# A change to a kernel

A Trainium2 kernel in raw Bass. Each change is traced through the code before it is run; then its result is given, and at the end why.

## The inputs

From the reference program:

~~~python
kernel_name = 'mk_prb_d1_jaxref_r8_7be27f'
_drawn_inputs = setup_inputs
def setup_inputs(seed: int=0):
    np.random.seed(seed)
    _w = jnp.asarray
    def _L0_attn_setup():
        import jax, jax.numpy as jnp
        import numpy as np
        N, L, D_IN, H, HD, D_OUT = (4, 256, 128, 16, 64, 128)
        DIM = H * HD
        key = jax.random.key(seed)
        ks = jax.random.split(key, 5)
        s_in = 1.0 / np.sqrt(D_IN)
        s_d = 1.0 / np.sqrt(DIM)
        return {'data': jax.random.normal(ks[0], (N, L, D_IN), jnp.float32), 'W_qkv': jax.random.uniform(ks[1], (D_IN, 3 * DIM), jnp.float32, -s_in, s_in), 'b_qkv': jax.random.uniform(ks[2], (3 * DIM,), jnp.float32, -s_in, s_in), 'W_out': jax.random.uniform(ks[3], (DIM, D_OUT), jnp.float32, -s_d, s_d), 'b_out': jax.random.uniform(ks[4], (D_OUT,), jnp.float32, -s_d, s_d)}
    _L0_attn_in = _L0_attn_setup()
    def _L0_ffn_setup():
        import jax, jax.numpy as jnp
        import numpy as np
        from jax import lax
        T, B, I, M, O = (32, 64, 128, 128, 128)
        def _xavier(key, shape):
            fan_out, fan_in = shape
            limit = float(np.sqrt(6.0 / (fan_in + fan_out)))
            return jax.random.uniform(key, shape, jnp.float32, -limit, limit)
        key = jax.random.key(seed)
        ks = jax.random.split(key, 9)
        x = jax.random.normal(ks[0], (T, B, I), jnp.float32)
        return {'x': x, 'wf': _xavier(ks[1], (M, I)), 'uf': _xavier(ks[2], (M, M)), 'bf': jnp.zeros((M,), jnp.float32), 'wi': _xavier(ks[3], (M, I)), 'ui': _xavier(ks[4], (M, M)), 'bi': jnp.zeros((M,), jnp.float32), 'wc': _xavier(ks[5], (M, I)), 'uc': _xavier(ks[6], (M, M)), 'bc': jnp.zeros((M,), jnp.float32), 'wo': _xavier(ks[7], (O, I)), 'uo': _xavier(ks[8], (O, M)), 'bo': jnp.zeros((O,), jnp.float32), 'in_c': jnp.zeros((M,), jnp.float32)}
    _L0_ffn_in = _L0_ffn_setup()
    _d = {'L0_attn_data': _L0_attn_in['data'], 'L0_attn_W_qkv': _L0_attn_in['W_qkv'], 'L0_attn_b_qkv': _L0_attn_in['b_qkv'], 'L0_attn_W_out': _L0_attn_in['W_out'], 'L0_attn_b_out': _L0_attn_in['b_out'], 'L0_ffn_wf': _L0_ffn_in['wf'], 'L0_ffn_uf': _L0_ffn_in['uf'], 'L0_ffn_bf': _L0_ffn_in['bf'], 'L0_ffn_wi': _L0_ffn_in['wi'], 'L0_ffn_ui': _L0_ffn_in['ui'], 'L0_ffn_bi': _L0_ffn_in['bi'], 'L0_ffn_wc': _L0_ffn_in['wc'], 'L0_ffn_uc': _L0_ffn_in['uc'], 'L0_ffn_bc': _L0_ffn_in['bc'], 'L0_ffn_wo': _L0_ffn_in['wo'], 'L0_ffn_uo': _L0_ffn_in['uo'], 'L0_ffn_bo': _L0_ffn_in['bo'], 'L0_ffn_in_c': _L0_ffn_in['in_c']}
    _x0 = _d['L0_attn_data']
    _d['L0_attn_data'] = jax.random.normal(jax.random.fold_in(jax.random.key(seed), 1), (8, 512, 128), dtype=_x0.dtype)
    del _x0
    return _d
def setup_inputs(seed=0):
    import zlib
    import numpy as np
    out = dict(_drawn_inputs(seed))
    spreads = {'L0_ffn_bf': (0.0, 0.736),
     'L0_ffn_bi': (0.0, 0.698),
     'L0_ffn_bc': (0.0, 0.1),
     'L0_ffn_bo': (0.0, 0.1),
     'L0_ffn_in_c': (0.0, 0.8)}
    factors = {'L0_attn_W_qkv': 3.775, 'L0_attn_b_out': 3.666}
    for name, (base, spread) in spreads.items():
        noise = np.random.default_rng([zlib.crc32(name.encode()), seed]).standard_normal(out[name].shape)
        drawn = base * np.exp(spread * noise) if base else spread * noise
        out[name] = jnp.asarray(drawn.astype(out[name].dtype))
    for name, factor in factors.items():
        out[name] = (out[name] * factor).astype(out[name].dtype)
    return out
~~~

## The kernel

This version passes the check below. Parts that the changes do not touch are left out, as marked.

~~~python
import concourse.bass as bass
from concourse import mybir
from contextlib import ExitStack
def build_block(nc, data, W_qkv, b_qkv, W_out, b_out, wf, uf, bf, wi, ui, bi, wc, uc, bc, wo, uo, bo, in_c, out):
    f32 = mybir.dt.float32
    f32r = mybir.dt.float32r
    ALU = mybir.AluOpType
    ACT = mybir.ActivationFunctionType
    AX = mybir.AxisListType
    P = 128
    N, L, D = data.shape
    DIM = W_qkv.shape[1] // 3
    PAIRS = DIM // P
    HD = P // 2
    TB = L // P
# ... lines 16 to 18 left out
    BIASES = 3 * PAIRS + 6
    B_V, B_OUT, B_F, B_I, B_C, B_O, IN_C = 2 * PAIRS, 3 * PAIRS, 25, 26, 27, 28, 29
    OWN = [slice(0, HD), slice(HD, P)]
    OTHER = [slice(HD, P), slice(0, HD)]
    AUX = [slice(HD, HD + 1), slice(0, 1)]
    data_t = data.rearrange("n (b p) d -> p n b d", p=P)
    out_t = out.rearrange("n (b p) d -> p n b d", p=P)
    Wo_v = W_out.rearrange("(c p) d -> p c d", p=P)
    ctx = ExitStack()
    with ctx:
        def sb(name, shape, dt=f32):
            return ctx.enter_context(nc.sbuf_tensor(name, shape, dt))
        def sem(name):
# ... lines 32 to 38 stand in the diff
        probs = sb("probs", [P, 2, 2, TB, L])
        XH = sb("XH", [P, N, L], f32r)
        XL = sb("XL", [P, N, L], f32r)
        WH = sb("WH", [P, 3 * DIM], f32r)
        WL = sb("WL", [P, 3 * DIM], f32r)
        WO = sb("WO", [P, PAIRS, D])
        VALL = sb("VALL", [P, TB, DIM])
        XSH = sb("XSH", [P, L], f32r)
# ... lines 47 to 92 stand in the diff
                                                             sem("bias_fold"), sem("bias_fin"))
        gw_tr, gw_hi, gw_lo = sem("gw_tr"), sem("gw_hi"), sem("gw_lo")
        bn_part, bn_done, std_done, rstd_done, xn_done, xt_done, xh_done, xl_done = (
# ... lines 96 to 110 stand in the diff
            sem("rd_done"), sem("out_done"))
        sum_part, sum_done, norm_done = sem("sum_part"), sem("sum_done"), sem("norm_done")
        d_dup = [sem("d_dup0"), sem("d_dup1")]
# ... lines 114 to 120 stand in the diff
        def dmas(n, s, each):
            return (4 * n + s // 2 + 1) * (16 * each)
        def batches(eng, step):
            step(0, True, False)
            with eng.Fori(1, N - 1) as n:
                step(n, False, False)
            step(N - 1, False, True)
# ... lines 128 to 150 stand in the diff
                sp.dma_start(XSL[:, :].bitcast(f32), XL[:, n, :].bitcast(f32)).then_inc(d_xs, 16)
            def duplicate_q(n, s):
                t = 8 * n + s
                sp.wait_ge(q_hi, 2 * t + 2)
                sp.sem_inc(passed_sp, 1)
                for h in range(2):
                    sp.dma_start(QB[OTHER[h], s % 4, h, :].bitcast(f32), QB[OWN[h], s % 4, h, :].bitcast(f32)).then_inc(d_dup[s % 2], 16)
            def copy_k(n, s):
                t = 8 * n + s
                wait(sp, st_done, 4 * t - 4)
                sp.sem_inc(passed_sp, 1)
                sp.wait_ge(k_hi, 2 * t + 2)
                sp.sem_inc(passed_sp, 1)
                for h in range(2):
                    sp.dma_start(KC[OWN[h], s % 2, h, :].bitcast(f32), KA[OWN[h], s % 4, h, :].bitcast(f32)).then_inc(d_kc[s % 2], 16)
# ... lines 166 to 181 left out
            def step(n, first, last):
                for s in range(PAIRS):
                    t = 8 * n + s
                    if not (last and s == 7):
                        copy_k(n, s + 1)
                    sp.wait_ge(v_evac, 8 * n + (4 if s < 4 else 8))
                    sp.sem_inc(passed_sp, 1)
                    wait(sp, pv_done, t - 1)
# ... lines 190 to 201 stand in the diff
                        stage_x(n + 1)
                    if not (last and s >= 6):
                        duplicate_q(n, s + 2)
# ... lines 205 to 215 stand in the diff
            pool.wait_ge(id0, 1)
            nc.gpsimd.affine_select(out=ident[:, :], in_=ident[:, :], compare_op=ALU.not_equal, fill=1.0, base=0,
                                    pattern=[[-1, P]], channel_multiplier=1).then_inc(id1, 1)
# ... lines 219 to 221 left out
            for h in range(2):
                nc.gpsimd.memset(KC[OTHER[h], :, h, :].bitcast(f32), 0.0).then_inc(pads_set, 1)
                pool.wait_ge(pads_set, 3 * h + 1)
                nc.gpsimd.memset(QC[OTHER[h], :, h, :].bitcast(f32), 0.0).then_inc(pads_set, 1)
# ... lines 226 to 228 left out
            pool.wait_ge(wh_done, 1)
            nc.gpsimd.tensor_tensor(WL[:, :], W_raw, WH[:, :], ALU.subtract).then_inc(wl_done, 1)
            def normalise(n, s):
# ... lines 232 to 240 stand in the diff
                wait(pool, den_done, t)
                e = probs[:, s % 2, :, :, :]
                nc.gpsimd.tensor_tensor(PSUMK[:, :, :], e[:, :, 0, :], e[:, :, 1, :], ALU.add).then_inc(sum_part, 1)
                pool.wait_ge(sum_part, 2 * t + 1)
                nc.gpsimd.tensor_tensor(PSUMK[:, :, :], PSUMK[:, :, :], e[:, :, 2, :], ALU.add).then_inc(sum_part, 1)
                pool.wait_ge(sum_part, 2 * t + 2)
                nc.gpsimd.tensor_tensor(PSUMK[:, :, :], PSUMK[:, :, :], e[:, :, 3, :], ALU.add).then_inc(sum_done, 1)
            def step(n, first, last):
                for s in range(PAIRS):
                    if not (first and s < 2):
                        normalise(n - int(s < 2), (s - 2) % PAIRS)
                    if not (first and s == 0):
                        sum_blocks(n - int(s < 1), (s - 1) % PAIRS)
            batches(pool, step)
# ... lines 255 to 258 left out
        def _(act):
            act.wait_ge(bias_tr, 1)
            nc.scalar.copy(bcol[:, 0:BIASES], misc[:, 0:BIASES]).then_inc(bias_col, 1)
            with act.Fori(0, N // 2) as m:
                for k in range(2):
# ... lines 264 to 266 left out
                    nc.scalar.activation(std[:, k, :], mv[:, k, :, 1], ACT.Sqrt, bias=epst[:, :]).then_inc(std_done, 1)
                for k in range(2):
                    n = 2 * m + k
                    act.wait_ge(xt_done, n + 1)
                    nc.scalar.copy(XH[:, n, :], st[:, k, 0, :]).then_inc(xh_done, 1)
            for k in range(2):
                act.wait_ge(gw_tr, k + 1)
                nc.scalar.mul(gwH[:, 4 * k:4 * k + 4, :], mx[:, k, :].rearrange("p (w m) -> p w m", m=P),
# ... lines 275 to 311 stand in the diff
                act.wait_ge(q_evac, t + 1)
                for h in range(2):
# ... lines 314 to 322 stand in the diff
                wait(act, d_vs[1], staged[1])
                nc.scalar.copy(VALL[:, tb, half * L:(half + 1) * L], misc[:, :]).then_inc(v_evac, 1)
# ... lines 325 to 335 stand in the diff
                wait(act, pv_done, t - 1)
                wait(act, sum_done, t - 1)
# ... lines 338 to 390 stand in the diff
                    dve.wait_ge(std_done, n + 1)
                    nc.vector.reciprocal(rstd[:, k, :], std[:, k, :]).then_inc(rstd_done, 1)
                    dve.wait_ge(rstd_done, n + 1)
                    for b in range(TB):
                        nc.vector.tensor_scalar(xn[:, k, b, :], x_all[:, n, b, :], mv[:, k, b, 0:1],
                                                rstd[:, k, b:b + 1], ALU.subtract, ALU.mult).then_inc(xn_done, 1)
                for k in range(2):
# ... lines 398 to 403 stand in the diff
                                               mx[:, k, :].rearrange("p (w m) -> p w m", m=P), 0.5 if k else 1.0,
                                               gwH[:, 4 * k:4 * k + 4, :], ALU.mult, ALU.subtract).then_inc(gw_lo, 1)
            dve.wait_ge(bias_col, 1)
# ... lines 407 to 438 stand in the diff
                for h in range(2):
                    dve.wait_ge(q_hi, 2 * t + h + 1)
                    nc.vector.tensor_tensor(QC[OWN[h], s % 2, h, :], Q32[OWN[h], s % 2, :], QB[OWN[h], s % 4, h, :],
                                            ALU.subtract).then_inc(q_lo, 1)
            def maxima(n, s, js):
                t = 8 * n + s
                for j in js:
                    if j == 0:
                        wait(dve, tm_done, t)
                    dve.wait_ge(mx_done, 8 * t + j + 1)
                    nc.vector.tensor_reduce(NM[:, j // 4, j % 4:j % 4 + 1], mx[:, j % 2, :], AX.X, ALU.max,
                                            negate=True).then_inc(red_done, 1)
            def turn_max(n, s):
                t = 8 * n + s
                dve.wait_ge(red_done, 8 * t + 8)
                wait(dve, d_m[s % 2], 128 * (4 * n + s // 2))
                nc.vector.transpose(TM[:, s % 2, :], NM[:, :, :].rearrange("p h c -> p (h c)")).then_inc(tm_done, 1)
# ... lines 456 to 476 stand in the diff
            lo_q(0, 0)
            maxima(0, 0, range(8))
# ... lines 479 to 497 stand in the diff
            def product(dst, terms):
                for i, (stationary, moving) in enumerate(terms):
                    last = nc.tensor.matmul(dst, stationary, moving, start=(i == 0), stop=(i == len(terms) - 1))
                return last
            pe.wait_ge(id1, 1)
            pe.wait_ge(ld_b, 16 * 7)
            nc.tensor.transpose(misc[:, 0:BIASES], brow[0:BIASES, :], ident[0:BIASES, 0:BIASES]).then_inc(bias_tr, 1)
            with pe.Fori(0, N // 2) as m:
                for k in range(2):
                    n = 2 * m + k
                    pe.wait_ge(xn_done, 4 * n + 4)
                    for b in range(TB):
                        last = nc.tensor.transpose(st[:, k, 0, b * P:(b + 1) * P], xn[:, k, b, :], ident[:, :])
                    last.then_inc(xt_done, 1)
            pe.wait_ge(ld_w, 16 * 8)
            for k in range(2):
                for i in range(4):
                    last = nc.tensor.transpose(mx[:, k, i * P:(i + 1) * P], w_raw[:, 4 * k + i, :], ident[:, :])
                last.then_inc(gw_tr, 1)
            pe.wait_ge(ld_wo, 16)
            pe.wait_ge(bias_col, 1)
            for c in range(PAIRS):
# ... lines 520 to 556 stand in the diff
                product(misc[:, :], [(WH[:, c], XH[:, nn, :]), (WL[:, c], XH[:, nn, :]),
                                     (WH[:, c], XL[:, nn, :])]).then_inc(done, 1)
            def project_v(half, tb):
                c = slice(2 * DIM + half * L, 2 * DIM + (half + 1) * L)
                b = slice(tb * P, (tb + 1) * P)
                product(misc[:, :], [(XSH[:, b], WH[:, c]), (XSL[:, b], WH[:, c]),
                                     (XSH[:, b], WL[:, c])]).then_inc(v_done, 1)
            def scores_for_max(n, s, js):
                t = 8 * n + s
                for j in js:
                    h, b = j // 4, j % 4
                    if j == 0:
                        pe.wait_ge(d_dup[s % 2], dmas(n, s, 2))
                        pe.wait_ge(k_lo, 2 * t + 2)
                    wait(pe, red_done, 8 * t + j - 1)
                    nc.tensor.matmul(mx[:, j % 2, :], QB[:, s % 4, h, b * P:(b + 1) * P], KA[:, s % 4, h, :],
                                     start=True, stop=True).then_inc(mx_done, 1)
            def scores(n, s, u):
# ... lines 575 to 581 left out
                for i in range(2):
# ... lines 583 to 585 left out
                    last = nc.tensor.matmul(st[:, h, i, :], KC[:, s % 2, h, b], QC[:, s % 2, h, :], start=False,
                                            stop=True)
                last.then_inc(st_done, 1)
            def values(n, s, kb):
                t = 8 * n + s
                if kb == 0:
                    pe.wait_ge(exp_done, 4 * t + 4)
                    pe.wait_ge(d_vs[s % 2], dmas(n, s, 1))
                    wait(pe, pv_evac, t)
                for h in range(2):
                    last = nc.tensor.matmul(pv[OWN[h], :], VS[:, s % 2, kb, h * HD:(h + 1) * HD],
                                            probs[:, s % 2, h, kb, :], start=(kb == 0), stop=(kb == TB - 1))
                if kb == TB - 1:
                    last.then_inc(pv_done, 1)
            def sums(n, s):
                t = 8 * n + s
                pe.wait_ge(sum_done, t + 1)
                for h in range(2):
                    last = nc.tensor.matmul(misc[OWN[h], :], ones[:, :], PSUMK[:, h, :], start=True, stop=True)
                last.then_inc(den_done, 1)
            def project_out():
                product(misc[:, :], [(WO[:, c, :], AT[:, c, :]) for c in range(PAIRS)]).then_inc(o_done, 1)
            def turn_out(n):
                pe.wait_ge(o_evac, n + 1)
# ... lines 610 to 616 stand in the diff
            for tb in range(TB):
                wait(pe, v_evac, tb)
# ... lines 619 to 625 stand in the diff
            scores_for_max(0, 0, range(8))
            pe.wait_ge(ones_set, 1)
            pe.wait_ge(pads_set, 6)
            def step(n, first, last):
# ... lines 630 to 681 stand in the diff
            batches(pe, step)
            for kb in range(TB):
                values(N - 1, 7, kb)
# ... lines 685 to 690 stand in the diff
_INS = ['L0_attn_data', 'L0_attn_W_qkv', 'L0_attn_b_qkv', 'L0_attn_W_out', 'L0_attn_b_out', 'L0_ffn_wf', 'L0_ffn_uf',
        'L0_ffn_bf', 'L0_ffn_wi', 'L0_ffn_ui', 'L0_ffn_bi', 'L0_ffn_wc', 'L0_ffn_uc', 'L0_ffn_bc', 'L0_ffn_wo',
# ... lines 693 to 709 left out
~~~

## The check

Each version is built for the chip and then run in the instruction-level simulator with its race detector on. The run must end, and the outputs must be finite and agree with the reference within bounds. A version can fail by a data race, a semaphore race, a deadlock, NaN or inf, wrong values, a read of memory that it has not written, or a refusal by the build. The simulator fills memory that was never written with NaN and refuses most reads of bytes that still belong to an earlier tile. The race detector takes semaphore waits and drains, with what follows from them, as order. Queue order serves between TensorE's matmuls and transposes, except in the row-tile case below; on another engine it does not order a compute instruction's write after an earlier compute instruction's read, whatever the distance. It also counts as data races, when nothing orders them, two engines on one PSUM bank and 32-partition quadrant, reads included; two matmuls from different row tiles of one tiling mode into one bank and quadrant; and two Pool instructions in which different Q7 cores both read or both write the same 16 partitions, the cores being counted from each operand's start partition. A wait on an engine's compute instruction covers its earlier compute instructions. Most reads of SBUF or PSUM bytes last written under another tensor's name are refused, padding included.

## Change 1, to the kernel above

~~~diff
--- before.py
+++ after.py
@@ -32,7 +32,6 @@
             return ctx.enter_context(nc.semaphore(name))
         ident = sb("ident", [P, P])
         ones = sb("ones", [P, HD])
-        brow = sb("brow", [32, P])
         bcol = sb("bcol", [P, 32])
         bhalf = sb("bhalf", [P, 2])
         bfin = sb("bfin", [P, 1])
@@ -47,46 +46,40 @@
         XSL = sb("XSL", [P, L], f32r)
         VS = sb("VS", [P, 2, TB, P])
         Q32 = sb("Q32", [P, 2, L])
-        K32 = sb("K32", [P, L])
         QB = sb("QB", [P, 4, 2, L], f32r)
         KA = sb("KA", [P, 4, 2, L], f32r)
         QC = sb("QC", [P, 2, 2, L], f32r)
         KC = sb("KC", [P, 2, 2, L], f32r)
         PSUMK = sb("PSUMK", [P, 2, L])
-        PVR = sb("PVR", [P, L])
-        DT = sb("DT", [P, L])
         R16 = sb("R16", [P, L // 32])
         RD = sb("RD", [P, L])
         AT = sb("AT", [P, PAIRS, L])
         OT = sb("OT", [P, L])
         RES = sb("RES", [P, TB, D])
-        OUTB = sb("OUTB", [P, TB, D])
+        gwH = sb("gwH", [P, 8, P], f32r)
+        gwL = sb("gwL", [P, 8, P], f32r)
+        DH = sb("DH", [P, L], f32r)
+        DL = sb("DL", [P, L], f32r)
         NM = sb("NM", [P, 2, 32])
         TM = sb("TM", [P, 2, 2 * 32])
-        stats = sb("stats", [P, 2 * TB, 6])
-        mv = sb("mv", [P, 2, TB, 2])
-        rstd = sb("rstd", [P, 2, TB])
-        std = sb("std", [P, 2, TB])
         epst = sb("epst", [P, 1])
         x_all = probs[:, 0, :, :, :].rearrange("p a b l -> p (a b l)").rearrange("p (n b d) -> p n b d", n=N, d=D)
         rest = probs[:, 1, :, :, :].rearrange("p a b l -> p (a b l)")
         W_raw = rest[:, 0:3 * DIM]
         w_raw = rest[:, 3 * DIM:3 * DIM + 8 * P].rearrange("p (w i) -> p w i", w=8)
         xn = AT[:, 0:2, :].rearrange("p a (b d) -> p a b d", d=D)
-        tf, ti, tg = AT[:, 2, :], AT[:, 3, :], AT[:, 4, :]
-        Dst = AT[:, 5, :]
-        Abuf, Bbuf = AT[:, 6, :], AT[:, 7, :]
-        HT = [tf, ti]
-        rsum = VALL[:, :, :].rearrange("p b c -> p (b c)").rearrange("p (n b d) -> p n b d", n=N, d=D)
-        gwH = QB[:, 0, :, :].rearrange("p a (w m) -> p (a w) m", m=P)
-        gwL = KA[:, 0, :, :].rearrange("p a (w m) -> p (a w) m", m=P)
-        DH, DL = QB[:, 1, 0, :], KA[:, 1, 0, :]
+        brow = AT[0:32, 2, 0:P]
+        stats = AT[:, 3, 0:12 * TB].rearrange("p (b c) -> p b c", c=6)
+        mv = AT[:, 3, P:P + 4 * TB].rearrange("p (k b c) -> p k b c", k=2, c=2)
+        std = AT[:, 3, 2 * P:2 * P + 2 * TB].rearrange("p (k b) -> p k b", k=2)
+        rstd = AT[:, 3, 3 * P:3 * P + 2 * TB].rearrange("p (k b) -> p k b", k=2)
+        state, tf, ti, tg = AT[:, 6, :], AT[:, 7, :], OT[:, :], RES[:, :, :].rearrange("p b d -> p (b d)")
         st = ctx.enter_context(nc.psum_tensor("st", [P, 2, 2, L], f32))
         mx = ctx.enter_context(nc.psum_tensor("mx", [P, 2, L], f32))
         pv = ctx.enter_context(nc.psum_tensor("pv", [P, L], f32))
         misc = ctx.enter_context(nc.psum_tensor("misc", [P, L], f32))
-        gate = [[st[:, 0, 0, :], st[:, 0, 1, :], mx[:, 0, :]], [st[:, 1, 0, :], st[:, 1, 1, :], mx[:, 1, :]]]
         passed_sp, passed_dve = sem("passed_sp"), sem("passed_dve")
+        ld_x0 = sem("ld_x0")
         ld_b, ld_x, ld_w, ld_W, ld_wo = sem("ld_b"), sem("ld_x"), sem("ld_w"), sem("ld_W"), sem("ld_wo")
         id0, id1, ones_set, pads_set, eps_set = sem("id0"), sem("id1"), sem("ones_set"), sem("pads_set"), sem("eps_set")
         bias_tr, bias_col, bias_half, bias_fold, bias_fin = (sem("bias_tr"), sem("bias_col"), sem("bias_half"),
@@ -96,15 +89,14 @@
             sem("bn_part"), sem("bn_done"), sem("std_done"), sem("rstd_done"), sem("xn_done"), sem("xt_done"),
             sem("xh_done"), sem("xl_done"))
         wh_done, wl_done = sem("wh_done"), sem("wl_done")
-        state, state_hi, state_lo, gates_done, t_done, ab_done = (
-            sem("state"), sem("state_hi"), sem("state_lo"), sem("gates_done"), sem("t_done"), sem("ab_done"))
-        h_done, ht_done, htr_done, r_done, out_rows = (sem("h_done"), sem("ht_done"), sem("htr_done"), sem("r_done"),
-                                                    sem("out_rows"))
+        state_done, state_hi, state_lo, gate_done, t_done, ab_done, h_done, ht_done = (
+            sem("state_done"), sem("state_hi"), sem("state_lo"), sem("gate_done"), sem("t_done"), sem("ab_done"),
+            sem("h_done"), sem("ht_done"))
         q_done, k_done, v_done, den_done, o_done, tr_done = (
             sem("q_done"), sem("k_done"), sem("v_done"), sem("den_done"), sem("o_done"), sem("tr_done"))
         st_done, mx_done, pv_done = sem("st_done"), sem("mx_done"), sem("pv_done")
-        q_evac, k_evac, v_evac, q_hi, k_hi, exp_done, pv_evac, o_evac = (
-            sem("q_evac"), sem("k_evac"), sem("v_evac"), sem("q_hi"), sem("k_hi"), sem("exp_done"),
+        q_evac, v_evac, q_hi, k_hi, exp_done, pv_evac, o_evac = (
+            sem("q_evac"), sem("v_evac"), sem("q_hi"), sem("k_hi"), sem("exp_done"),
             sem("pv_evac"), sem("o_evac"))
         q_lo, k_lo, red_done, tm_done, den_used, r16_done, rd_done, out_done = (
             sem("q_lo"), sem("k_lo"), sem("red_done"), sem("tm_done"), sem("den_used"), sem("r16_done"),
@@ -114,7 +106,7 @@
         d_kc = [sem("d_kc0"), sem("d_kc1")]
         d_m = [sem("d_m0"), sem("d_m1")]
         d_vs = [sem("d_vs0"), sem("d_vs1")]
-        d_xs, d_res = sem("d_xs"), sem("d_res")
+        d_xs, d_res, out_rows = sem("d_xs"), sem("d_res"), sem("out_rows")
         def wait(eng, s, value):
             if not (isinstance(value, int) and value <= 0):
                 eng.wait_ge(s, value)
@@ -128,23 +120,16 @@
         block = ctx.enter_context(nc.Block())
         @block.sync
         def _(sp):
+            sp.dma_start(x_all[:, 0:2, :, :], data_t[:, 0:2, :, :]).then_inc(ld_x0, 16)
             sp.dma_start(brow[0:3 * PAIRS, :], b_qkv.rearrange("(c r) -> c r", r=P)).then_inc(ld_b, 16)
             for i, v in enumerate((b_out, bf, bi, bc, bo, in_c)):
                 sp.dma_start(brow[B_OUT + i:B_OUT + i + 1, :], v.rearrange("(a r) -> a r", a=1)).then_inc(ld_b, 16)
-            for n in range(0, N, 2):
+            for n in range(2, N, 2):
                 sp.dma_start(x_all[:, n:n + 2, :, :], data_t[:, n:n + 2, :, :]).then_inc(ld_x, 16)
-                sp.wait_ge(ld_x, 8 * n + 16)
-                sp.sem_inc(passed_sp, 1)
+            sp.dma_start(W_raw, W_qkv).then_inc(ld_W, 16)
             for i, w in enumerate((wf, wi, wc, wo, uf, ui, uc, uo)):
                 sp.dma_start(w_raw[:, i, :], w).then_inc(ld_w, 16)
-            sp.dma_start(W_raw, W_qkv).then_inc(ld_W, 16)
             sp.dma_start(WO[:, :, :], Wo_v).then_inc(ld_wo, 16)
-            with sp.Fori(0, N // 2) as m:
-                for k in range(2):
-                    sp.wait_ge(r_done, 2 * m + k + 1)
-                    sp.sem_inc(passed_sp, 1)
-                    sp.dma_start(out_t[:, 2 * m + k, :, :],
-                                 rsum[:, 2 * m + k, :, :]).then_inc(out_rows, 16)
             def stage_x(n):
                 sp.wait_ge(xl_done, N)
                 sp.dma_start(XSH[:, :].bitcast(f32), XH[:, n, :].bitcast(f32)).then_inc(d_xs, 16)
@@ -190,12 +175,15 @@
                     sp.sem_inc(passed_sp, 1)
                     sp.dma_start(VS[:, s % 2, :, :], VALL[:, :, s * P:(s + 1) * P]).then_inc(d_vs[s % 2], 16)
                     if s == 0 and not first:
-                        sp.wait_ge(out_rows, 16 * N)
-                        sp.dma_start(RES[:, :, :], out_t[:, n - 1, :, :]).then_inc(d_res, 16)
+                        sp.wait_ge(state_lo, N + 1)
+                        sp.dma_start(RES[:, :, :], data_t[:, n - 1, :, :]).then_inc(d_res, 16)
                     if s == 3 and not first:
                         sp.wait_ge(out_done, n)
                         sp.sem_inc(passed_sp, 1)
-                        sp.dma_start(out_t[:, n - 1, :, :], OUTB[:, :, :]).then_inc(out_rows, 16)
+                        sp.dma_start(out_t[:, n - 1, :, :], RES[:, :, :]).then_inc(out_rows, 16)
+                    if s == 7 and not first:
+                        sp.wait_ge(out_rows, 16 * n)
+                        sp.sem_inc(passed_sp, 1)
                     if s == 4 and not last:
                         sp.wait_ge(v_done, 8 * n + 8)
                         sp.sem_inc(passed_sp, 1)
@@ -205,11 +193,10 @@
                     if not (last and s == 7):
                         place_max(n, s + 1)
             batches(sp, step)
-            sp.wait_ge(out_done, N - 1)
-            sp.dma_start(RES[:, :, :], out_t[:, N - 1, :, :]).then_inc(d_res, 16)
+            sp.dma_start(RES[:, :, :], data_t[:, N - 1, :, :]).then_inc(d_res, 16)
             sp.wait_ge(out_done, N)
-            sp.dma_start(out_t[:, N - 1, :, :], OUTB[:, :, :]).then_inc(out_rows, 16)
-            sp.wait_ge(out_rows, 16 * 2 * N)
+            sp.dma_start(out_t[:, N - 1, :, :], RES[:, :, :]).then_inc(out_rows, 16)
+            sp.wait_ge(out_rows, 16 * N)
         @block.gpsimd
         def _(pool):
             nc.gpsimd.memset(ident[:, :], 0.0).then_inc(id0, 1)
@@ -232,9 +219,7 @@
                 t = 8 * n + s
                 pool.wait_ge(rd_done, t + 1)
                 pool.wait_ge(pv_evac, t + 1)
-                if s % PAIRS == 0:
-                    wait(pool, o_done, n)
-                nc.gpsimd.tensor_tensor(AT[:, s % PAIRS, :], PVR[:, :], RD[:, :], ALU.mult).then_inc(norm_done, 1)
+                nc.gpsimd.tensor_tensor(AT[:, s % PAIRS, :], AT[:, s % PAIRS, :], RD[:, :], ALU.mult).then_inc(norm_done, 1)
             def sum_blocks(n, s):
                 t = 8 * n + s
                 pool.wait_ge(exp_done, 4 * t + 4)
@@ -275,37 +260,23 @@
                               0.5 if k else 1.0).then_inc(gw_hi, 1)
             act.wait_ge(ld_W, 16)
             nc.scalar.copy(WH[:, :], W_raw).then_inc(wh_done, 1)
-            act.wait_ge(bias_half, 1)
-            with act.Fori(0, N // 2) as m:
-                for k in range(2):
-                    n = 2 * m + k
-                    act.wait_ge(state, n + 1)
-                    nc.scalar.copy(DH, Dst).then_inc(state_hi, 1)
-                    act.wait_ge(gates_done, 3 * n + 1)
-                    nc.scalar.activation(tf, gate[k][0], ACT.Tanh, bias=bhalf[:, 0:1], scale=0.5).then_inc(t_done, 1)
-                    act.wait_ge(gates_done, 3 * n + 2)
-                    nc.scalar.activation(ti, gate[k][1], ACT.Tanh, bias=bhalf[:, 1:2], scale=0.5).then_inc(t_done, 1)
-                    act.wait_ge(gates_done, 3 * n + 3)
-                    nc.scalar.activation(tg, gate[k][2], ACT.Tanh, bias=bcol[:, B_C:B_C + 1]).then_inc(t_done, 1)
-            act.wait_ge(state, N + 1)
-            nc.scalar.copy(DH, Dst).then_inc(state_hi, 1)
-            with act.Fori(0, N // 2) as m:
-                for k in range(2):
-                    n = 2 * m + k
-                    act.wait_ge(h_done, n + 1)
-                    nc.scalar.activation(HT[k], st[:, k, 0, :], ACT.Tanh, bias=bcol[:, B_O:B_O + 1]).then_inc(ht_done, 1)
+            def tanh_gate(s, g):
+                act.wait_ge(gate_done, 3 * s + g + 1)
+                nc.scalar.activation((tf, ti, tg)[g], misc[:, :], ACT.Tanh,
+                                     bias=bcol[:, B_C:B_C + 1] if g == 2 else bhalf[:, g:g + 1],
+                                     scale=1.0 if g == 2 else 0.5).then_inc(t_done, 1)
+            def hi_state(step):
+                act.wait_ge(state_done, step + 1)
+                nc.scalar.copy(DH[:, :], state).then_inc(state_hi, 1)
+            def tanh_h(n):
+                act.wait_ge(h_done, n + 1)
+                nc.scalar.activation(OT[:, :], misc[:, :], ACT.Tanh, bias=bcol[:, B_O:B_O + 1]).then_inc(ht_done, 1)
             def evac_q(n, s):
                 t = 8 * n + s
                 act.wait_ge(q_done, t + 1)
                 wait(act, q_lo, 2 * t - 2)
                 nc.scalar.activation(Q32[:, s % 2, :], misc[:, :], ACT.Identity,
                                      bias=bcol[:, s % PAIRS:s % PAIRS + 1]).then_inc(q_evac, 1)
-            def evac_k(n, s):
-                t = 8 * n + s
-                act.wait_ge(k_done, t + 1)
-                wait(act, k_lo, 2 * t)
-                nc.scalar.activation(K32[:, :], misc[:, :], ACT.Identity,
-                                     bias=bcol[:, PAIRS + s % PAIRS:PAIRS + s % PAIRS + 1]).then_inc(k_evac, 1)
             def hi_q(n, s):
                 t = 8 * n + s
                 wait(act, st_done, 4 * t - 12)
@@ -314,9 +285,10 @@
                     nc.scalar.copy(QB[OWN[h], s % 4, h, :], Q32[OWN[h], s % 2, :]).then_inc(q_hi, 1)
             def hi_k(n, s):
                 t = 8 * n + s
-                act.wait_ge(k_evac, t + 1)
-                for h in range(2):
-                    nc.scalar.copy(KA[OWN[h], s % 4, h, :], K32[OWN[h], :]).then_inc(k_hi, 1)
+                act.wait_ge(k_done, t + 1)
+                for h in range(2):
+                    nc.scalar.activation(KA[OWN[h], s % 4, h, :], misc[OWN[h], :], ACT.Identity,
+                                         bias=bcol[OWN[h], PAIRS + s % PAIRS:PAIRS + s % PAIRS + 1]).then_inc(k_hi, 1)
             def evac_v(group, half, tb, staged):
                 act.wait_ge(v_done, group + 1)
                 wait(act, d_vs[0], staged[0])
@@ -325,11 +297,9 @@
             def evac_pv(n, s):
                 t = 8 * n + s
                 act.wait_ge(pv_done, t + 1)
-                wait(act, norm_done, t)
-                nc.scalar.copy(PVR[:, :], pv[:, :]).then_inc(pv_evac, 1)
-            def evac_o(n):
-                act.wait_ge(o_done, n + 1)
-                nc.scalar.activation(OT[:, :], misc[:, :], ACT.Identity, bias=bfin[:, :]).then_inc(o_evac, 1)
+                if s == 0:
+                    wait(act, o_done, n)
+                nc.scalar.copy(AT[:, s % PAIRS, :], pv[:, :]).then_inc(pv_evac, 1)
             def exps(n, s, u):
                 t = 8 * n + s
                 act.wait_ge(st_done, 4 * t + u + 1)
@@ -338,53 +308,61 @@
                 kb = 2 * (u // 2)
                 nc.scalar.activation(probs[:, s % 2, u % 2, kb:kb + 2, :], st[:, u % 2, :, :], ACT.Exp,
                                      scale=SCALE).then_inc(exp_done, 1)
-            act.wait_ge(bias_fin, 1)
-            act.wait_ge(out_rows, 16 * N)
+            act.wait_ge(bias_half, 1)
+            act.wait_ge(wl_done, 1)
+            act.wait_ge(gw_tr, 2)
+            act.wait_ge(xl_done, N)
             for tb in range(TB):
                 evac_v(tb, 0, tb, (0, 0))
             for s in range(2):
                 evac_q(0, s)
-                evac_k(0, s)
                 hi_q(0, s)
                 hi_k(0, s)
             def step(n, first, last):
                 for s in range(PAIRS):
                     ahead = not (last and s >= 6)
-                    if s == 2 and not first:
-                        evac_o(n - 1)
+                    if first:
+                        hi_state(s)
                     if ahead:
                         evac_q(n, s + 2)
+                    if s == 0 and not first:
+                        tanh_h(n - 1)
+                    if first:
+                        tanh_gate(s, 0)
                     exps(n, s, 0)
                     if ahead:
                         hi_q(n, s + 2)
-                        evac_k(n, s + 2)
+                        hi_k(n, s + 2)
+                    if first:
+                        tanh_gate(s, 1)
                     exps(n, s, 1)
-                    if ahead:
-                        hi_k(n, s + 2)
                     if s < 4:
                         evac_v(4 + 8 * n + s, 1, s, (64 * n, 64 * n))
                     elif not last:
                         evac_v(4 + 8 * n + s, 0, s - 4, (64 * n + 32, 64 * n + 32))
+                    if first:
+                        tanh_gate(s, 2)
                     exps(n, s, 2)
                     if not (first and s == 0):
-                        evac_pv(n, s - 1)
+                        evac_pv(n - int(s < 1), (s - 1) % PAIRS)
                     exps(n, s, 3)
+                if first:
+                    hi_state(N)
             batches(act, step)
             evac_pv(N - 1, 7)
-            evac_o(N - 1)
+            tanh_h(N - 1)
         @block.vector
         def _(dve):
             nc.vector.memset(epst[:, :], EPS).then_inc(eps_set, 1)
-            with dve.Fori(0, N // 2) as m:
+            def layernorm(m):
                 for k in range(2):
                     n = 2 * m + k
-                    if k == 0:
-                        dve.wait_ge(ld_x, 16 * m + 16)
                     for b in range(TB):
                         nc.vector.bn_stats(stats[:, TB * k + b, :], x_all[:, n, b, :]).then_inc(bn_part, 1)
                     for b in range(TB):
                         dve.wait_ge(bn_part, 4 * n + b + 1)
-                        dve.sem_inc(passed_dve, 1)
+                        if not isinstance(m, int):
+                            dve.sem_inc(passed_dve, 1)
                         nc.vector.bn_aggr(mv[:, k, b, :], stats[:, TB * k + b, :]).then_inc(bn_done, 1)
                 for k in range(2):
                     n = 2 * m + k
@@ -398,6 +376,11 @@
                     n = 2 * m + k
                     dve.wait_ge(xh_done, n + 1)
                     nc.vector.tensor_tensor(XL[:, n, :], st[:, k, 0, :], XH[:, n, :], ALU.subtract).then_inc(xl_done, 1)
+            dve.wait_ge(ld_x0, 16)
+            layernorm(0)
+            dve.wait_ge(ld_x, 16 * (N // 2 - 1))
+            with dve.Fori(1, N // 2) as m:
+                layernorm(m)
             for k in range(2):
                 dve.wait_ge(gw_hi, k + 1)
                 nc.vector.scalar_tensor_tensor(gwL[:, 4 * k:4 * k + 4, :],
@@ -407,32 +390,26 @@
             nc.vector.tensor_scalar(bhalf[:, :], bcol[:, B_F:B_F + 2], 0.5, None, ALU.mult).then_inc(bias_half, 1)
             dve.wait_ge(bias_fold, 1)
             nc.vector.tensor_tensor(bfin[:, :], misc[:, 0:1], bcol[:, B_OUT:B_OUT + 1], ALU.add).then_inc(bias_fin, 1)
-            nc.vector.tensor_scalar(Dst, bcol[:, IN_C:IN_C + 1].to_broadcast([P, L]), 2.0, None,
-                                    ALU.mult).then_inc(state, 1)
-            with dve.Fori(0, N) as n:
-                dve.wait_ge(state_hi, n + 1)
-                nc.vector.tensor_tensor(DL, Dst, DH, ALU.subtract).then_inc(state_lo, 1)
-                dve.wait_ge(t_done, 3 * n + 1)
-                nc.vector.scalar_tensor_tensor(Abuf, tf, 1.0, Dst, ALU.add, ALU.mult).then_inc(ab_done, 1)
-                dve.wait_ge(t_done, 3 * n + 3)
-                nc.vector.scalar_tensor_tensor(Bbuf, ti, 1.0, tg, ALU.add, ALU.mult).then_inc(ab_done, 1)
-                dve.wait_ge(ab_done, 2 * n + 2)
-                nc.vector.scalar_tensor_tensor(Dst, Abuf, 0.5, Bbuf, ALU.mult, ALU.add).then_inc(state, 1)
-            dve.wait_ge(state_hi, N + 1)
-            nc.vector.tensor_tensor(DL, Dst, DH, ALU.subtract).then_inc(state_lo, 1)
-            with dve.Fori(0, N // 2) as m:
-                for k in range(2):
-                    n = 2 * m + k
-                    dve.wait_ge(htr_done, n + 1)
-                    nc.vector.tensor_tensor(rsum[:, n, :, :],
-                                            st[:, k, 1, :].rearrange("p (b d) -> p b d", d=D), x_all[:, n, :, :],
-                                            ALU.add).then_inc(r_done, 1)
+            nc.vector.tensor_scalar(state, bcol[:, IN_C:IN_C + 1].to_broadcast([P, L]), 2.0, None,
+                                    ALU.mult).then_inc(state_done, 1)
+            def lo_state(step):
+                dve.wait_ge(state_hi, step + 1)
+                nc.vector.tensor_tensor(DL[:, :], state, DH[:, :], ALU.subtract).then_inc(state_lo, 1)
+            def keep(s):
+                dve.wait_ge(t_done, 3 * s + 1)
+                nc.vector.scalar_tensor_tensor(tf, tf, 1.0, state, ALU.add, ALU.mult).then_inc(ab_done, 1)
+            def update(s):
+                dve.wait_ge(t_done, 3 * s + 3)
+                nc.vector.scalar_tensor_tensor(ti, ti, 1.0, tg, ALU.add, ALU.mult).then_inc(ab_done, 1)
+                dve.wait_ge(ab_done, 2 * s + 2)
+                nc.vector.scalar_tensor_tensor(state, tf, 0.5, ti, ALU.mult, ALU.add).then_inc(state_done, 1)
             def lo_k(n, s):
                 t = 8 * n + s
                 for h in range(2):
                     dve.wait_ge(k_hi, 2 * t + h + 1)
-                    nc.vector.tensor_tensor(KA[OTHER[h], s % 4, h, :], K32[OWN[h], :], KA[OWN[h], s % 4, h, :],
-                                            ALU.subtract).then_inc(k_lo, 1)
+                    nc.vector.scalar_tensor_tensor(KA[OTHER[h], s % 4, h, :], misc[OWN[h], :],
+                                                   bcol[OWN[h], PAIRS + s % PAIRS:PAIRS + s % PAIRS + 1],
+                                                   KA[OWN[h], s % 4, h, :], ALU.add, ALU.subtract).then_inc(k_lo, 1)
             def lo_q(n, s):
                 t = 8 * n + s
                 wait(dve, st_done, 4 * t - 4)
@@ -456,21 +433,23 @@
             def divisors(n, s):
                 t = 8 * n + s
                 dve.wait_ge(den_done, t + 1)
-                wait(dve, rd_done, t)
-                nc.vector.transpose(DT[:, :], misc[:, :]).then_inc(den_used, 1)
+                wait(dve, norm_done, t)
+                nc.vector.transpose(RD[:, :], misc[:, :]).then_inc(den_used, 1)
                 dve.wait_ge(den_used, t + 1)
-                nc.vector.reciprocal(R16[:, :], DT[:, :].rearrange("p (c j) -> p c j", j=32)[:, :, 0]).then_inc(r16_done, 1)
+                nc.vector.reciprocal(R16[:, :], RD[:, :].rearrange("p (c j) -> p c j", j=32)[:, :, 0]).then_inc(r16_done, 1)
                 dve.wait_ge(r16_done, t + 1)
-                wait(dve, norm_done, t)
                 nc.vector.transpose(RD[:, :].rearrange("p (c j) -> p c j", j=32),
                                     R16[:, :].unsqueeze(2).to_broadcast([P, L // 32, 32])).then_inc(rd_done, 1)
+            def join(n):
+                dve.wait_ge(o_done, n + 1)
+                dve.wait_ge(ht_done, n + 1)
+                nc.vector.scalar_tensor_tensor(OT[:, :], misc[:, :], bfin[:, :], OT[:, :], ALU.add,
+                                               ALU.add).then_inc(o_evac, 1)
             def finish(n):
                 dve.wait_ge(tr_done, n + 1)
                 dve.wait_ge(d_res, 16 * n + 16)
-                dve.wait_ge(out_rows, 16 * (N + n))
-                nc.vector.tensor_tensor(OUTB[:, :, :], misc[:, :].rearrange("p (b d) -> p b d", d=D), RES[:, :, :],
+                nc.vector.tensor_tensor(RES[:, :, :], misc[:, :].rearrange("p (b d) -> p b d", d=D), RES[:, :, :],
                                         ALU.add).then_inc(out_done, 1)
-            dve.wait_ge(out_rows, 16 * N)
             dve.wait_ge(ones_set, 2)
             lo_k(0, 0)
             lo_k(0, 1)
@@ -479,19 +458,31 @@
             turn_max(0, 0)
             def step(n, first, last):
                 for s in range(PAIRS):
+                    if first:
+                        lo_state(s)
                     if not (last and s == 7):
-                        lo_q(n, s + 1)
-                        maxima(n, s + 1, range(0, 6))
-                        maxima(n, s + 1, range(6, 8))
-                        turn_max(n, s + 1)
+                        maxima(n, s + 1, range(0, 5))
                     if not (last and s >= 6):
                         lo_k(n, s + 2)
+                    if not (last and s == 7):
+                        maxima(n, s + 1, range(5, 7))
+                        if s == 1 and not first:
+                            join(n - 1)
+                        maxima(n, s + 1, range(7, 8))
+                        turn_max(n, s + 1)
+                        lo_q(n, s + 1)
+                    if first:
+                        keep(s)
+                        update(s)
                     if not (first and s == 0):
                         divisors(n, s - 1)
                     if s == 2 and not first:
                         finish(n - 1)
+                if first:
+                    lo_state(N)
             batches(dve, step)
             divisors(N - 1, 7)
+            join(N - 1)
             finish(N - 1)
         @block.tensor
         def _(pe):
@@ -520,37 +511,12 @@
                 last = nc.tensor.matmul(misc[:, 0:1], WO[:, c, :], bcol[:, B_V + c:B_V + c + 1], start=(c == 0),
                                         stop=(c == PAIRS - 1))
             last.then_inc(bias_fold, 1)
-            pe.wait_ge(gw_lo, 2)
-            pe.wait_ge(xl_done, N)
-            with pe.Fori(0, N // 2) as m:
-                for k in range(2):
-                    n = 2 * m + k
-                    for g in range(3):
-                        for i, (w, x) in enumerate(((gwH, XH), (gwL, XH), (gwH, XL))):
-                            nc.tensor.matmul(gate[k][g], w[:, g, :], x[:, n, :], start=(i == 0), stop=False)
-                    pe.wait_ge(state_hi, n + 1)
-                    for g in range(3):
-                        nc.tensor.matmul(gate[k][g], gwH[:, 4 + g, :], DH, start=False, stop=False)
-                        nc.tensor.matmul(gate[k][g], gwL[:, 4 + g, :], DH, start=False, stop=False)
-                    pe.wait_ge(state_lo, n + 1)
-                    for g in range(3):
-                        nc.tensor.matmul(gate[k][g], gwH[:, 4 + g, :], DL, start=False,
-                                         stop=True).then_inc(gates_done, 1)
-            pe.wait_ge(state_lo, N + 1)
-            with pe.Fori(0, N // 2) as m:
-                for k in range(2):
-                    n = 2 * m + k
-                    product(st[:, k, 0, :], [(gwH[:, 3, :], XH[:, n, :]), (gwL[:, 3, :], XH[:, n, :]),
-                                             (gwH[:, 3, :], XL[:, n, :]), (gwH[:, 7, :], DH), (gwL[:, 7, :], DH),
-                                             (gwH[:, 7, :], DL)]).then_inc(h_done, 1)
-                for k in range(2):
-                    n = 2 * m + k
-                    pe.wait_ge(ht_done, n + 1)
-                    for b in range(TB):
-                        last = nc.tensor.transpose(st[:, k, 1, b * P:(b + 1) * P], HT[k][:, b * P:(b + 1) * P],
-                                                   ident[:, :])
-                    last.then_inc(htr_done, 1)
-                pe.wait_ge(r_done, 2 * m + 2)
+            def recurrence(g, n, done, at):
+                pe.wait_ge(state_hi, at + 1)
+                pe.wait_ge(state_lo, at + 1)
+                product(misc[:, :], [(gwH[:, g, :], XH[:, n, :]), (gwL[:, g, :], XH[:, n, :]),
+                                     (gwH[:, g, :], XL[:, n, :]), (gwH[:, 4 + g, :], DH[:, :]),
+                                     (gwL[:, 4 + g, :], DH[:, :]), (gwH[:, 4 + g, :], DL[:, :])]).then_inc(done, 1)
             def project(n, s, column, done):
                 nn = n + s // PAIRS
                 c = slice(column + (s % PAIRS) * P, column + (s % PAIRS) * P + P)
@@ -610,7 +576,8 @@
                 for b in range(TB):
                     last = nc.tensor.transpose(misc[:, b * P:(b + 1) * P], OT[:, b * P:(b + 1) * P], ident[:, :])
                 last.then_inc(tr_done, 1)
-            pe.wait_ge(out_rows, 16 * N)
+            pe.wait_ge(gw_lo, 2)
+            pe.wait_ge(xl_done, N)
             pe.wait_ge(bias_fin, 1)
             pe.wait_ge(wl_done, 1)
             pe.wait_ge(d_xs, 32)
@@ -619,7 +586,7 @@
                 project_v(0, tb)
             pe.wait_ge(v_evac, TB)
             for s in range(2):
-                wait(pe, k_evac, s)
+                wait(pe, k_lo, 2 * s)
                 project(0, s, 0, q_done)
                 pe.wait_ge(q_evac, s + 1)
                 project(0, s, DIM, k_done)
@@ -630,52 +597,79 @@
                 for s in range(PAIRS):
                     t = 8 * n + s
                     ahead = not (last and s >= 6)
-                    if not (last and s == 7):
-                        scores_for_max(n, s + 1, range(0, 3))
-                    if s == 2 and not first:
-                        pe.wait_ge(o_evac, n)
-                    elif s == 3 and not first:
+                    behind = not (first and s == 0)
+                    def maxima_part(j):
+                        if not (last and s == 7):
+                            scores_for_max(n, s + 1, (j,))
+                    maxima_part(0)
+                    if s == 3 and not first:
                         pe.wait_ge(out_done, n)
-                    elif first and s <= 1:
-                        pe.wait_ge(v_evac if s else k_evac, 5 if s else 2)
+                    elif first and s == 0:
+                        pe.wait_ge(k_lo, 4)
+                    elif first and s == 1:
+                        pe.wait_ge(t_done, 3)
                     else:
                         pe.wait_ge(den_used, t - 1)
                     if ahead:
                         project(n, s + 2, 0, q_done)
-                    if not (first and s == 0):
+                    maxima_part(1)
+                    if behind:
                         values(n, s - 1, 0)
+                    if first:
+                        pe.wait_ge(q_evac, t + 3)
+                        recurrence(0, s, gate_done, s)
+                    elif s == 0:
+                        pe.wait_ge(q_evac, t + 3)
+                        recurrence(3, n - 1, h_done, N)
+                    maxima_part(2)
                     scores(n, s, 0)
-                    if not (last and s == 7):
-                        scores_for_max(n, s + 1, range(3, 6))
+                    maxima_part(3)
+                    if first:
+                        pe.wait_ge(t_done, 3 * s + 1)
+                    elif s == 0:
+                        pe.wait_ge(ht_done, n)
+                    elif ahead:
+                        pe.wait_ge(q_evac, t + 3)
                     if ahead:
-                        pe.wait_ge(q_evac, t + 3)
                         project(n, s + 2, DIM, k_done)
-                    if not (first and s == 0):
+                    maxima_part(4)
+                    if behind:
                         values(n, s - 1, 1)
+                    if first:
+                        pe.wait_ge(k_lo, 2 * t + 6)
+                        recurrence(1, s, gate_done, s)
+                    maxima_part(5)
                     scores(n, s, 1)
-                    if not (last and s == 7):
-                        scores_for_max(n, s + 1, range(6, 8))
-                    if ahead:
-                        pe.wait_ge(k_evac, t + 3)
+                    maxima_part(6)
+                    if first:
+                        pe.wait_ge(t_done, 3 * s + 2)
+                    elif ahead:
+                        pe.wait_ge(k_lo, 2 * t + 6)
+                    if s == 1 and not first:
+                        pe.wait_ge(norm_done, 8 * n)
+                        project_out()
+                        pe.wait_ge(o_evac, n)
                     if s == 4 and not last:
                         pe.wait_ge(d_xs, 32 * n + 64)
                     if s < 4:
                         project_v(1, s)
                     elif not last:
                         project_v(0, s - 4)
-                    if not (first and s == 0):
+                    maxima_part(7)
+                    if behind:
                         values(n, s - 1, 2)
+                    if first:
+                        pe.wait_ge(v_evac, 4 + t + 1)
+                        recurrence(2, s, gate_done, s)
                     scores(n, s, 2)
-                    if s < 4 or not last:
+                    if first:
+                        pe.wait_ge(t_done, 3 * s + 3)
+                    elif s < 4 or not last:
                         pe.wait_ge(v_evac, 4 + t + 1)
-                    if not (first and s == 0):
+                    if behind:
                         sums(n, s - 1)
                         values(n, s - 1, 3)
                     scores(n, s, 3)
-                    if s == 1 and not first:
-                        pe.wait_ge(den_used, t)
-                        pe.wait_ge(norm_done, 8 * n)
-                        project_out()
                     if s == 2 and not first:
                         pe.wait_ge(den_used, t)
                         turn_out(n - 1)
@@ -685,6 +679,8 @@
             pe.wait_ge(den_used, 8 * N - 1)
             sums(N - 1, 7)
             pe.wait_ge(den_used, 8 * N)
+            recurrence(3, N - 1, h_done, N)
+            pe.wait_ge(ht_done, N)
             pe.wait_ge(norm_done, 8 * N)
             project_out()
             turn_out(N - 1)
~~~

### Trace

1. Hunks in order.
- `brow`, `K32`, `PVR`, `DT`, `OUTB` and the `stats` family go; `gwH`, `gwL`, `DH`, `DL` become f32r tensors.
- Aliases: `brow`=`AT` row 2; `stats`/`mv`/`std`/`rstd`=row 3; `state`=row 6, `tf`=row 7, `ti`=`OT`, `tg`=`RES`.
- Semaphores: `ld_x0`, `state_done`, `gate_done` added; `k_evac`, `r_done`, `htr_done` removed.
- SP: x loads split; `RES` is loaded from `data_t` and stored; new `out_rows` counts.
- Pool: `normalise` in place in `AT`.
- ACT: `tanh_gate`, `hi_state`, `tanh_h`; `hi_k` reads `misc`; `evac_pv` writes `AT`.
- DVE: `layernorm`, `lo_state`, `keep`, `update`, `join`; `lo_k` reads `misc`; `divisors` uses `RD` twice; step reordered.
- PE: `recurrence` into `misc`, inside the attention step.
Sizes: N=8, L=512, PAIRS=8, TB=4.

2. Space, bytes per partition. Removed: `brow` 512, four tensors of 2048, `stats` family 320, total 9024. Added: `gwH`, `gwL` 8192, `DH`, `DL` 4096, total 12288. Growth is 3264. New total: `probs` 32768, `XH`/`XL` 32768, `WH`/`WL` 24576, `WO` 4096, `VALL` 16384, `XSH`/`XSL` 4096, `VS` 4096, `Q32` 4096, `QB`/`KA` 32768, `QC`/`KC` 16384, `PSUMK` 4096, `RD` 2048, `AT` 16384, `OT`/`RES` 4096, new tensors 12288, `ident` 512, `ones` 256, `NM` 256, `TM` 512, `bcol` 128, `R16` 64, `bhalf`/`bfin`/`epst` 16: 212688. The Trainium skill ("SBUF — State Buffer") gives about 208 KiB usable, about 212,800 bytes, so little more than 100 remain before padding. It fits narrowly.

3. Loads. `ld_x0` has one DMA, waited at 16; `ld_x` has three, waited at `16 * (N // 2 - 1)` = 48, the full count. The row-3 aliases occupy columns 0:48, 128:144, 256:264, 384:392, disjoint, each written under the name `AT` before its read.

4. New operand: `lo_k`. Inputs are `misc[OWN[h]]` in PSUM, pointer `bcol[OWN[h]]` and `KA[OWN[h]]` in SBUF. One PSUM tensor input is legal, and the two SBUF inputs start on the same partition (0 or 64). The shifted output `KA[OTHER[h]]` is unchanged. Do ACT and DVE meet on `misc`? `hi_k` h=1 reads partitions 64–127 while `lo_k` h=0, released at `k_hi` 2t+1, reads 0–63: different quadrants. `lo_k` h=1 waits for `k_hi` 2t+2. `join` and `finish` each have one PSUM tensor input.

5. Users of `misc` in batch 0, step s, in PE order. q projection (after `k_lo` 4, `t_done` 3 or `den_used` t−1); gate 0 after `q_evac` t+3; k projection after `t_done` 3s+1; gate 1 after `k_lo` 2t+6 (pair t+2 gives 2(t+2)+2); `project_v` after `t_done` 3s+2; gate 2 after `v_evac` 5+t; `sums` after `t_done` 3s+3. For s=2 the wait `den_used` 1 covers `sums(0,0)` of step 1. Every writer waits for the previous reader.

6. Later batches. s=0: the h recurrence follows `q_evac` t+3, the k projection follows `ht_done` n. s=1: `project_out` follows `k_lo` 2t+6, and `project_v` follows `o_evac` n. s=2: `turn_out` follows `den_used` t; s=3 waits `out_done` n. Last batch s=6, 7: `sums` has no `v_evac` wait, yet the top wait `den_used` t−1 (61, 62) covers `sums` of pairs 60, 61. The tail waits `den_used` 63, 64, `ht_done` 8, `o_evac` 8. The chain is whole.

7. Recurrence buffers. `hi_state(s)` rewrites `DH`: `state_done` s+1 follows `update(s-1)`, which waited `t_done` 3s, hence gate 2 of step s−1 and, through its `state_lo` wait, `lo_state(s-1)`. `DL` follows by `state_hi` s+1. `tf`, `ti`, `tg` are rewritten after `gate_done`, which follows `state_hi`, then `state_done`. `update` overwrites `state` after `ab_done` 2s+2. On ACT the `bcol` and `bhalf` readers wait `bias_half`. The values match the old loop: x index s, final state at `at`=N.

8. `AT` rows 6, 7 against `evac_pv`. `evac_pv(0,6)` runs in ACT step 7 after `pv_done` 7; `values(0,6,3)` follows PE's `t_done` 24 wait. Does it overwrite `state` while `update(7)` still uses it? `update(7)` waits only for `t_done` 24 and `ab_done` 16; its last instruction writes row 6, and `keep(7)` reads row 6 after `t_done` 22. On ACT the order in step 7 is `tanh_gate(7,2)`, `exps`, `evac_pv(0,6)`, `exps`, `hi_state(8)`.

9. Waits before that copy: `pv_done` 7, and in `exps(0,7,2)` `st_done` 31, `pv_done` 6, `sum_done` 6. What DVE work do they imply? PE before `values(0,6,3)` waited `red_done` for `maxima_part(7)` of pair 8 (value 8·8+7−1 = 70), `k_lo` 20, and `sum_done` 7 in `sums(0,6)`. On DVE step 7 the order is `lo_state(7)`, maxima, `lo_k`, maxima, `turn_max`, `lo_q`, `keep(7)`, `update(7)`, `divisors(0,6)`. `red_done` 70 and `k_lo` 20 both come before `keep(7)`. The waits inside `scores(0,7,·)` are left out; the printed `lo_q` and `turn_max` for pair 7 stand in DVE step 6. Pool's `sum_blocks(0,6)` waits `exp_done` 28 and `den_done` 6, after `normalise(0,5)` with `rd_done` 6, from DVE step 6. No printed wait places `evac_pv(0,6)` after or before `keep(7)` and `update(7)`.

10. Consequence. ACT's `nc.scalar.copy(AT[:, 6, :], pv[:, :])` and DVE's `scalar_tensor_tensor(state, tf, 0.5, ti, ...)` both write row 6, and `keep(7)` reads it, unordered. The reverse edge is absent too: `update(7)` waits on `t_done` 24, an ACT instruction issued before the copy. The only extra wait in `evac_pv`, `o_done`, applies at `s == 0`. The lifetime is also wrong on any schedule: `hi_state(8)` reads row 6 after the copy is issued, and `project_out` later needs pair 6's output there. One of the two values is lost, so either the final state or head pair 6 of batch 0 is corrupted.

11. Row 7. `evac_pv(0,7)` runs in batch 1 step 0, after ACT's `hi_state(N)` waited `state_done` 9, so `tf` is dead by then. Its call passes s=7, so `o_done` is skipped; for later batches row 7 is rewritten after `evac_pv(n,0)` waited `o_done` n. Rows 0–3 are first rewritten after `xl_done` N and `bias_half`.

12. `RES` and `OT`. The load waits `state_lo` 9, after `update(7)` read `tg`. For n≥2 it follows `out_rows` 16(n−1), waited at s=7 of the batch before; the tail load follows `out_rows` 112. `tanh_h(n-1)` rewrites `OT` after `h_done` n, behind `turn_out(n-2)` in PE order. `RD` is rewritten after `norm_done` t, and after `r16_done` t+1 for the second transpose.

13. Deadlock before step 7? DVE step s: `lo_k(s+2)` sits after maxima 0–4; PE issues part 4 just after the k projection, needing `red_done` through j=2, then waits `k_lo`. `maxima` j=4 needs only `mx_done`, so it resolves. Part 7 needs j=5, done before `join`, whose `o_done` precedes it on PE. `lo_state(0)` follows the prologue maxima, which PE supplies before its step. `divisors(s-1)` waits `norm_done` s−1, from Pool step s, needing `rd_done` s−1 and `pv_evac` s−1 from step s−1. No cycle appears in the printed lines.

14. Weighing. The space margin of little more than 100 bytes leaves a small chance of a build refusal, which would come first. Otherwise the run reaches batch 0 step 7, where `evac_pv(0,6)` and `keep(7)`/`update(7)` touch `AT` row 6 with nothing between them, on every schedule. Wrong values follow from the same overlap but show only at the end. The forecast is a data race.

Verdict before the run: it fails with a data race (chance of passing: 3 in 100).

### Result

The version failed with a data race.

~~~text
RaceCondition: Single-core race (core 0)
WRITE(AT) without proper synchronization with prior op WRITE(AT) which is DVE instruction #287, but this WRITE is only synchronized with DVE instructions through #279.
Prior Instruction I-2786 : DVE TensorScalarPtr wait:S[ab_done]>=16 out=[dt.float32@AT_set+3072:[[4096, 128], [1, 512]]] in=[dt.float32@AT_set+3584:[[4096, 128], [1, 512]], 0.5, dt.float32@OT_set:[[512, 128], [1, 512]]] op0=AluOpType.mult reverse0=False op1=AluOpType.add reverse1=False apply_transpose=False is_tensor_scalar_addr=False is_scalar_tensor_tensor=True is_tensor_tensor_scan=False negate_second_output=False  update:S[state_done]++1
Current Instruction I-1556 : ACT TensorCopy wait:S[pv_done]>=7 out=[dt.float32@AT_set+3072:[[4096, 128], [1, 512]]] in=[dt.float32@pv_set:[[512, 128], [1, 512]]]  update:S[pv_evac]++1
~~~

## Trying a fix

Steps 8 to 10 found this: I-1556 is `evac_pv(0,6)`, writing `AT` row 6 after `pv_done` 7; I-2786 is `update(7)`, DVE #287, beyond the covered #279. Moving `state` to row 7 preserves its lifetime; `tf` in row 6 needs `state_done` 9 before that copy.

~~~diff
--- before.py
+++ after.py
@@ -74,5 +74,5 @@
         std = AT[:, 3, 2 * P:2 * P + 2 * TB].rearrange("p (k b) -> p k b", k=2)
         rstd = AT[:, 3, 3 * P:3 * P + 2 * TB].rearrange("p (k b) -> p k b", k=2)
-        state, tf, ti, tg = AT[:, 6, :], AT[:, 7, :], OT[:, :], RES[:, :, :].rearrange("p b d -> p (b d)")
+        state, tf, ti, tg = AT[:, 7, :], AT[:, 6, :], OT[:, :], RES[:, :, :].rearrange("p b d -> p (b d)")
         st = ctx.enter_context(nc.psum_tensor("st", [P, 2, 2, L], f32))
         mx = ctx.enter_context(nc.psum_tensor("mx", [P, 2, L], f32))
@@ -345,4 +345,6 @@
                     exps(n, s, 2)
                     if not (first and s == 0):
+                        if first and s == PAIRS - 1:
+                            act.wait_ge(state_done, N + 1)
                         evac_pv(n - int(s < 1), (s - 1) % PAIRS)
                     exps(n, s, 3)
~~~

`state_done` 9 puts the row 6 copy after `keep(7)` and `update(7)`; ACT has already issued `tanh_gate(7,2)`, so no cycle shows. Row 7 is overwritten only after `pv_done` 8, which follows PE's wait for `state_lo` 9 and so both final reads of `state`. Space is unchanged. The main risk is a second fault in batch 1 or later, hidden by the early stop. Chance of passing: 82 in 100.

The patched version passed the check.

The run confirms that the swapped rows with the wait close the race, and that batch 1 onward hid no second fault; the patched version was not run on a chip. The patch cures the fault: the update that raises `state_done` to 9 is also the last reader of `tf`, so the wait adds no spare order. Given up is the overlap of pair 6's copy, and the exponentials behind it on ACT, with `update(7)`. Neither hunk was tested alone.

## Why change 1 failed

The deciding rule comes from the check: between two engines only semaphore waits and drains, with what follows from them, give order. Before the change `evac_pv` wrote `PVR`, the state lay in row 5, and `act.wait_ge(out_rows, 16 * N)` held attention until the recurrence had ended.

A chip would be harmed, by the code: in the failing version one row must hold both the final state and pair 6's output, so at least one is lost in either order. If the copy lands before `keep(7)`, both are lost, which the "either" of step 10 leaves out: `keep(7)` reads pair 6's output as the state, and `update(7)` then overwrites that output.

The trace in hindsight. The forecast of a data race was right. Step 8 and the missing order in step 10 hold and decide the case. Step 9 rested on left-out waits in `scores`; the message confirms that they do not bring ACT past the write in `update(7)`. Step 2's margin of little more than 100 bytes rested on an approximate limit and unknown padding; the build accepted the kernel. The run reached step 7 without deadlock, in line with step 13. The lifetime clash of step 10 is gone in the patched version, where `state` lives in row 7, which `evac_pv(0,7)` refills only in batch 1.

To carry over. When a recurrence is interleaved with another loop and its buffers alias rows that the other loop fills, find the step at which each row is first refilled and compare it with the last write and read of the alias. A value needed after that step needs another home, or the refill must come later. For a scratch value it is enough that the refill is ordered after its last reader, by a wait of its own or by what follows from other waits.
